# A change to a kernel

A Trainium2 kernel in raw Bass. Each change is traced through the code before it is run; then its result is given, and at the end why.

## The inputs

The reference program's inputs, by name, type and shape:

~~~text
x: float32 [4, 256, 256]
ctx_1024: float32 [4, 256, 128]
L0_xattn_in_proj_w: float32 [256, 128]
L0_xattn_conv_w: float32 [256, 4]
L0_xattn_conv_b: float32 [256]
L0_xattn_x_proj_w: float32 [40, 256]
L0_xattn_dt_proj_w: float32 [256, 8]
L0_xattn_dt_proj_b: float32 [256]
L0_xattn_A_log: float32 [256, 16]
L0_xattn_D: float32 [256]
L0_ffn_w1: float32 [1024, 256]
L0_ffn_g1: float32 [256]
L0_ffn_w2: float32 [1024, 256]
L0_ffn_g2: float32 [256]
L0_ffn_w3: float32 [256, 1024]
L0_ffn_g3: float32 [1024]
~~~

## The kernel

This version passes the check below.

~~~python
from contextlib import ExitStack
import numpy as np
import concourse.bass as bass
from concourse import mybir
ALU = mybir.AluOpType
ACT = mybir.ActivationFunctionType
AX = mybir.AxisListType.X
F32 = mybir.dt.float32
BF16 = mybir.dt.bfloat16
P = 128
B, L, DM, DI, DS, DC, DR = 4, 256, 128, 256, 16, 4, 8
D, H = 256, 1024
T = B * L
HALF = T // 2
NE = DI // P
NK = L // P
PAIRS = DS // 2
SPLIT = 3
QUAD = 32
DT_ROW = SPLIT * QUAD
XP = DT_ROW + DR
MAGIC = 12582912.0
LN_EPS, RMS_EPS, AMAX_MIN, QMAX = 1e-5, 1e-8, 1e-4, 127.0
C_CONVW, C_CONVB, C_DTB, C_ALOG, C_D, C_END = 0, 8, 10, 12, 44, 46
BANK_B, BANK_C, BANK_Y, BANK_T, BANK_GATE, BANK_UP, BANK_T2 = 0, 2, 3, 4, 5, 6, 7
def build(nc, params, ctx_t, in_w, xproj_w, dt_w, x, w1, w2, w3, g12, g3, out):
    with ExitStack() as stack:
        def sb(name, shape, dt=F32):
            return stack.enter_context(nc.sbuf_tensor(name, shape, dt))
        def sem(name):
            return stack.enter_context(nc.semaphore(name))
        ps = stack.enter_context(nc.psum_tensor("ps", [P, 8, 512], F32))
        prm = sb("prm", [P, C_END])
        ctx_sb = sb("ctx_sb", [P, T])
        inw = sb("inw", [P, DI])
        xpw = sb("xpw", [P, NE, XP])
        dtw = sb("dtw", [P, DI])
        xin = sb("xin", [P, B, NK, D])
        wraw = sb("wraw", [P, 3, 2048])
        wq = sb("wq", [P, 3, 2048], BF16)
        g12b = sb("g12b", [P, 2, D])
        g3b = sb("g3b", [P, H])
        ident = sb("ident", [P, P])
        eye = sb("eye", [DT_ROW, QUAD], BF16)
        sel = sb("sel", [DT_ROW, QUAD, P], BF16)
        ones = sb("ones", [P, P])
        negm = sb("negm", [P, 1])
        rhalf = sb("rhalf", [P, 8])
        aneg = sb("aneg", [P, NE, DS])
        dhalf = sb("dhalf", [P, NE])
        xc = sb("xc", [P, NE, T])
        tmp = sb("tmp", [P, NE, T])
        u2 = sb("u2", [P, NE, T])
        ex = sb("ex", [P, NE, T])
        lo = sb("lo", [P, NE, T])
        pos = sb("pos", [P, NE, T])
        delta = sb("delta", [P, NE, T])
        du = sb("du", [P, NE, T])
        xd = sb("xd", [XP, T])
        parts = sb("parts", [DT_ROW, T], BF16)
        rest = sb("rest", [DT_ROW, HALF])
        mid = sb("mid", [DT_ROW, HALF], BF16)
        decay = sb("decay", [P, 2, 2, NE, L])
        bu = sb("bu", [P, 2, 2, NE, L])
        state = sb("state", [P, 2, 2, NE, L])
        hc = sb("hc", [P, 2, 2, NE, L])
        crow = sb("crow", [P, 2, 2, L])
        zst = sb("zst", [P, 8, 6])
        zmv = sb("zmv", [P, 8, 2])
        zr = sb("zr", [P, 8])
        zb = sb("zb", [P, 8])
        wsum = sb("wsum", [P, 3])
        ws = sb("ws", [P, 8, 3])
        yd = sb("yd", [P, NE, L])
        x1 = sb("x1", [P, NK, D])
        st = sb("st", [P, NK, 6])
        mv = sb("mv", [P, NK, 2])
        vs = sb("vs", [P, NK])
        rr = sb("rr", [P, NK])
        amax = sb("amax", [P, NK, 2])
        am = sb("am", [P, NK, 2])
        rcp = sb("rcp", [P, NK, 2])
        fq = sb("fq", [P, NK, 2])
        c1 = sb("c1", [P, NK])
        c2 = sb("c2", [P, NK])
        cc = sb("cc", [P, NK])
        ccsq = sb("ccsq", [P, NK])
        xq = sb("xq", [P, NK, 4, P], BF16)
        gt = sb("gt", [P, 2, 512])
        pm = sb("pm", [P, 512])
        hsq = sb("hsq", [P, H], BF16)
        ssq = sb("ssq", [P, NK])
        ms = sb("ms", [P, NK])
        r3 = sb("r3", [P, NK])
        rr3 = sb("rr3", [P, NK])
        amax3 = sb("amax3", [P, NK])
        am3 = sb("am3", [P, NK])
        rcp3 = sb("rcp3", [P, NK])
        f3 = sb("f3", [P, NK])
        so = sb("so", [P, NK])
        hqt = sb("hqt", [P, 8, P], BF16)
        ob = sb("ob", [P, NK, D])
        zhalf = ex[:].rearrange("p e (c l) -> p (e c) l", l=L)
        sz = pos[:].rearrange("p e (c l) -> p (e c) l", l=L)
        tq = xc[:, 0, :].rearrange("p (k g d) -> p k g d", k=NK, g=2)
        hb = tmp
        hg = lo
        names = """ld_params ld_ctx ld_proj ld_x ld_w ld_g consts eye_ready sel_ready proj_done conv_init
        conv_tap u_tanh u_done xdbl_done xd_done split_step split_done dtpre_done abs_done softplus_exp
        relu_done lo_step lo_done ln_done delta_step delta_done du_done alog_exp aneg_done
        zst_done zmv_done zscale_step zscale_done zhalf_done ztanh_done sz_done
        wabs_done wtotal_done ws_step winv_done wln_in wln_done wat_done wtanh_done wq_done
        bcast_b bcast_c decay_done bmul_done scan_done crow_done hc_done y_done
        gate_add gate_done yt_done x1_done st_done mv_done vs_done rr_done centred amax_done am_done
        rcp_done fq_done c1_done cc_step cc_done tq_done tqt_done xq_done ab_done gtanh_done pm_done hid_done
        ssq_done hg_done ms_done r3_done rr3_done amax3_done am3_done rcp3_done f3_done hq_done hqt_ps
        hqt_done o_done out_done""".split()
        s = {n: sem(n) for n in names}
        stored = [sem(f"stored{k}") for k in range(NK)]
        block = stack.enter_context(nc.Block())
        @block.sync
        def _(sp):
            sp.dma_start(prm[:], params).then_inc(s["ld_params"], 16)
            sp.dma_start(inw[:], in_w).then_inc(s["ld_ctx"], 16)
            sp.dma_start(ctx_sb[:], ctx_t).then_inc(s["ld_ctx"], 16)
            sp.dma_start(xpw[:], xproj_w.rearrange("(e p) r -> p e r", p=P)).then_inc(s["ld_proj"], 16)
            sp.dma_start(dtw[DT_ROW:XP, :], dt_w).then_inc(s["ld_proj"], 16)
            for n, w in enumerate((w1, w2, w3)):
                sp.dma_start(wraw[:, n, :].rearrange("p (k o) -> p k o", o=w.shape[1]),
                             w.rearrange("(k p) o -> p k o", p=P)).then_inc(s["ld_w"], 16)
            sp.dma_start(xin[:], x.rearrange("b (k p) d -> p b k d", p=P)).then_inc(s["ld_x"], 16)
            sp.dma_start(g12b[:], g12.partition_broadcast(P)).then_inc(s["ld_g"], 16)
            sp.dma_start(g3b[:], g3.partition_broadcast(P)).then_inc(s["ld_g"], 16)
            for b in range(B):
                for k in range(NK):
                    sp.wait_ge(s["out_done"], NK * b + k + 1)
                    sp.dma_start(out[b, k * P:(k + 1) * P, :], ob[:, k, :]).then_inc(stored[k], 16)
            for k in range(NK):
                sp.wait_ge(stored[k], 16 * B)
        @block.tensor
        def _(pe):
            pe.wait_ge(s["ld_ctx"], 32)
            for h in range(2):
                for e in range(NE):
                    pe.matmul(ps[:, 2 * h + e, :], inw[:, e * P:(e + 1) * P], ctx_sb[:, h * HALF:(h + 1) * HALF],
                              start=True, stop=True).then_inc(s["proj_done"], 1)
            pe.wait_ge(s["ld_proj"], 32)
            for h in range(2):
                pe.wait_ge(s["u_done"], NE * (h + 1))
                for e in range(NE):
                    last = pe.matmul(ps[0:XP, 4 + h, :], xpw[:, e, :], u2[:, e, h * HALF:(h + 1) * HALF],
                                     start=e == 0, stop=e == NE - 1)
                last.then_inc(s["xdbl_done"], 1)
            for h in range(2):
                pe.wait_ge(s["xd_done"], h + 1)
                for e in range(NE):
                    pe.matmul(ps[:, 2 * h + e, :], dtw[DT_ROW:XP, e * P:(e + 1) * P],
                              xd[DT_ROW:XP, h * HALF:(h + 1) * HALF], start=True, stop=True
                              ).then_inc(s["dtpre_done"], 1)
            pe.wait_ge(s["wabs_done"], 3)
            pe.wait_ge(s["consts"], 3)
            pe.matmul(ps[:, 6, 0:3], ones[:], wsum[:], start=True, stop=True).then_inc(s["wtotal_done"], 1)
            def spread_b(g):
                b, j = divmod(g, PAIRS)
                if g >= 2:
                    pe.wait_ge(s["bmul_done"], g - 1)
                for n in range(2):
                    last = pe.matmul(ps[:, BANK_B + g % 2, n * L:(n + 1) * L], sel[:, 2 * j + n, :],
                                     parts[:, b * L:(b + 1) * L], start=True, stop=True)
                last.then_inc(s["bcast_b"], 1)
            def spread_c(g):
                b, j = divmod(g, PAIRS)
                if g >= 1:
                    pe.wait_ge(s["crow_done"], g)
                for n in range(2):
                    last = pe.matmul(ps[:, BANK_C, n * L:(n + 1) * L], sel[:, DS + 2 * j + n, :],
                                     parts[:, b * L:(b + 1) * L], start=True, stop=True)
                last.then_inc(s["bcast_c"], 1)
            def sum_states(g):
                b, j = divmod(g, PAIRS)
                pe.wait_ge(s["hc_done"], g + 1)
                if j == 0 and b:
                    pe.wait_ge(s["gate_add"], b)
                for n in range(2):
                    last = pe.matmul(ps[:, BANK_Y, :], ident[:], hc[:, g % 2, n].rearrange("p e l -> p (e l)"),
                                     start=j == 0 and n == 0, stop=j == PAIRS - 1 and n == 1)
                last.then_inc(s["y_done"], 1)
            def gate_up(b, k, hh):
                m = 2 * (NK * b + k) + hh
                pe.wait_ge(s["xq_done"], NK * b + k + 1)
                if m:
                    pe.wait_ge(s["hid_done"], m)
                for g, bank in ((0, BANK_GATE), (1, BANK_UP)):
                    for kt in range(2):
                        last = pe.matmul(ps[:, bank, :], xq[:, k, 2 * g + kt, :],
                                         wq[:, g, kt * H + hh * 512:kt * H + hh * 512 + 512],
                                         start=kt == 0, stop=kt == 1)
                last.then_inc(s["ab_done"], 1)
            def down(b, k):
                i = NK * b + k
                pe.wait_ge(s["hq_done"], i + 1)
                for r in range(2):
                    pe.wait_ge(s["hqt_done"], 2 * i + r)
                    for c in range(4):
                        at = (4 * r + c) * P
                        last = pe.transpose(ps[:, BANK_T2, c * P:(c + 1) * P], hg[:, k, at:at + P], ident[:])
                    last.then_inc(s["hqt_ps"], 1)
                pe.wait_ge(s["hqt_done"], 2 * i + 2)
                if k:
                    pe.wait_ge(s["out_done"], i)
                for c in range(8):
                    last = pe.matmul(ps[:, BANK_T, 0:D], hqt[:, c, :], wq[:, 2, c * D:(c + 1) * D],
                                     start=c == 0, stop=c == 7)
                last.then_inc(s["o_done"], 1)
            def ffn(b, slot):
                if slot == 0:
                    pe.wait_ge(s["gate_done"], b + 1)
                    if b:
                        pe.wait_ge(s["out_done"], NK * b)
                    for k in range(NK):
                        for e in range(NE):
                            last = pe.transpose(ps[:, BANK_T, k * D + e * P:k * D + (e + 1) * P],
                                                yd[:, e, k * P:(k + 1) * P], ident[:])
                    last.then_inc(s["yt_done"], 1)
                if slot == 2:
                    for k, bank in ((0, BANK_T), (1, BANK_T2)):
                        pe.wait_ge(s["tq_done"], NK * b + k + 1)
                        if k == 0:
                            pe.wait_ge(s["x1_done"], b + 1)
                        elif b:
                            pe.wait_ge(s["hqt_done"], 2 * NK * b)
                        for c in range(4):
                            last = pe.transpose(ps[:, bank, c * P:(c + 1) * P],
                                                tq[:, k, c // 2, (c % 2) * P:(c % 2) * P + P], ident[:])
                        last.then_inc(s["tqt_done"], 1)
                if slot == 3:
                    if b == 0:
                        pe.wait_ge(s["wq_done"], 3)
                    gate_up(b, 0, 0)
                if slot == 4:
                    gate_up(b, 0, 1)
                    gate_up(b, 1, 0)
                if slot == 5:
                    gate_up(b, 1, 1)
                if slot == 6:
                    down(b, 0)
                if slot == 7:
                    down(b, 1)
            pe.wait_ge(s["sel_ready"], 1)
            pe.wait_ge(s["split_done"], 2)
            pe.wait_ge(s["relu_done"], 4)
            for g in range(3):
                if g < 2:
                    spread_b(g)
                    spread_c(g)
                else:
                    spread_b(g)
            for g in range(B * PAIRS):
                b, j = divmod(g, PAIRS)
                if g + 3 < B * PAIRS:
                    spread_b(g + 3)
                if g + 2 < B * PAIRS:
                    spread_c(g + 2)
                sum_states(g)
                if b:
                    ffn(b - 1, j)
            for j in range(PAIRS):
                ffn(B - 1, j)
        @block.scalar
        def _(act):
            act.wait_ge(s["ld_params"], 16)
            act.activation(aneg[:].rearrange("p e n -> p (e n)"), prm[:, C_ALOG:C_D], ACT.Exp
                           ).then_inc(s["alog_exp"], 1)
            for h in range(2):
                for e in range(NE):
                    act.wait_ge(s["proj_done"], 2 * h + e + 1)
                    act.activation(xc[:, e, h * HALF:(h + 1) * HALF], ps[:, 2 * h + e, :], ACT.Identity,
                                   bias=prm[:, C_CONVB + e:C_CONVB + e + 1],
                                   scale=prm[:, C_CONVW + 4 * e + 3:C_CONVW + 4 * e + 4]).then_inc(s["conv_init"], 1)
            for h in range(2):
                for e in range(NE):
                    act.wait_ge(s["conv_tap"], 3 * (2 * h + e + 1))
                    act.activation(tmp[:, e, h * HALF:(h + 1) * HALF], xc[:, e, h * HALF:(h + 1) * HALF],
                                   ACT.Tanh, scale=0.5).then_inc(s["u_tanh"], 1)
            for h in range(2):
                act.wait_ge(s["xdbl_done"], h + 1)
                act.activation(xd[:, h * HALF:(h + 1) * HALF], ps[0:XP, 4 + h, :], ACT.Copy, scale=0.5
                               ).then_inc(s["xd_done"], 1)
            for n in range(3):
                act.wait_ge(s["ld_w"], 48)
                act.activation(wq[:, n, :], wraw[:, n, :], ACT.Abs, accum_out=wsum[:, n:n + 1]
                               ).then_inc(s["wabs_done"], 1)
            act.wait_ge(s["u_done"], 4)
            for i in range(4):
                h, e = divmod(i, 2)
                act.wait_ge(s["dtpre_done"], i + 1)
                half = slice(h * HALF, (h + 1) * HALF)
                act.activation(tmp[:, e, half], ps[:, i, :], ACT.Abs,
                               bias=prm[:, C_DTB + e:C_DTB + e + 1]).then_inc(s["abs_done"], 1)
                act.activation(pos[:, e, half], ps[:, i, :], ACT.Relu,
                               bias=prm[:, C_DTB + e:C_DTB + e + 1]).then_inc(s["relu_done"], 1)
                act.wait_ge(s["abs_done"], i + 1)
                act.activation(ex[:, e, half], tmp[:, e, half], ACT.Exp, scale=-1.0
                               ).then_inc(s["softplus_exp"], 1)
            act.wait_ge(s["softplus_exp"], 4)
            for h in range(2):
                act.activation(tmp[:, :, h * HALF:(h + 1) * HALF], ex[:, :, h * HALF:(h + 1) * HALF], ACT.Ln,
                               bias=1.0).then_inc(s["ln_done"], 1)
            act.wait_ge(s["wln_in"], 1)
            act.activation(ws[:, 4, :], ws[:, 3, :], ACT.Ln).then_inc(s["wln_done"], 1)
            def decays(g):
                b, j = divmod(g, PAIRS)
                if g == 0:
                    act.wait_ge(s["aneg_done"], 1)
                    act.wait_ge(s["consts"], 3)
                if j == 0 and b in (0, 2):
                    act.wait_ge(s["delta_done"], b // 2 + 1)
                if g >= 2:
                    act.wait_ge(s["scan_done"], g - 1)
                for n in range(2):
                    for e in range(NE):
                        last = act.activation(decay[:, g % 2, n, e, 1:L], delta[:, e, b * L + 1:(b + 1) * L],
                                              ACT.Exp, scale=aneg[:, e, 2 * j + n:2 * j + n + 1])
                last.then_inc(s["decay_done"], 1)
            def copy_c(g):
                act.wait_ge(s["bcast_c"], g + 1)
                if g >= 2:
                    act.wait_ge(s["hc_done"], g - 1)
                act.activation(crow[:, g % 2].rearrange("p n l -> p (n l)"), ps[:, BANK_C, :], ACT.Copy
                               ).then_inc(s["crow_done"], 1)
            def gate_tanh(b, k, hh):
                m = 2 * (NK * b + k) + hh
                act.wait_ge(s["ab_done"], m + 1)
                if k == 0 and hh == 0:
                    act.wait_ge(s["c1_done"], b + 1)
                if m >= 2:
                    act.wait_ge(s["pm_done"], m - 1)
                act.activation(gt[:, m % 2, :], ps[:, BANK_GATE, :], ACT.Tanh, scale=c1[:, k:k + 1]
                               ).then_inc(s["gtanh_done"], 1)
            def square(b, k):
                i = NK * b + k
                act.wait_ge(s["hid_done"], 2 * (i + 1))
                if i:
                    act.wait_ge(s["ssq_done"], i)
                if b:
                    act.wait_ge(s["ms_done"], i - 1)
                act.activation(hsq[:], hb[:, k, :], ACT.Square, scale=float(H) ** -0.5,
                               accum_out=ssq[:, k:k + 1]).then_inc(s["ssq_done"], 1)
            def copy_hq(b, k):
                i = NK * b + k
                for r in range(2):
                    act.wait_ge(s["hqt_ps"], 2 * i + r + 1)
                    if i:
                        act.wait_ge(s["o_done"], i)
                    act.activation(hqt[:, 4 * r:4 * r + 4, :].rearrange("p c t -> p (c t)"), ps[:, BANK_T2, :],
                                   ACT.Identity, bias=negm[:, 0:1]).then_inc(s["hqt_done"], 1)
            def ffn(b, slot):
                if slot == 4:
                    for k, bank in ((0, BANK_T), (1, BANK_T2)):
                        act.wait_ge(s["tqt_done"], NK * b + k + 1)
                        if b:
                            act.wait_ge(s["ab_done"], 4 * b)
                        act.activation(xq[:, k].rearrange("p c t -> p (c t)"), ps[:, bank, :], ACT.Identity,
                                       bias=negm[:, 0:1]).then_inc(s["xq_done"], 1)
                    gate_tanh(b, 0, 0)
                if slot == 5:
                    gate_tanh(b, 0, 1)
                    gate_tanh(b, 1, 0)
                if slot == 6:
                    gate_tanh(b, 1, 1)
                    square(b, 0)
                if slot == 7:
                    square(b, 1)
                    copy_hq(b, 0)
                if slot == 8:
                    copy_hq(b, 1)
            for g in range(B * PAIRS):
                b, j = divmod(g, PAIRS)
                decays(g)
                copy_c(g)
                if b == 0:
                    if j == 0:
                        act.wait_ge(s["zscale_done"], 1)
                        act.wait_ge(s["delta_done"], 2)
                    act.activation(sz[:, j, :], xin[:].rearrange("p b k d -> p (b k) d")[:, j, :], ACT.Tanh,
                                   bias=zb[:, j:j + 1], scale=zr[:, j:j + 1]).then_inc(s["ztanh_done"], 1)
                    if 1 <= j <= 3:
                        if j == 1:
                            act.wait_ge(s["winv_done"], 1)
                        act.activation(wraw[:, j - 1, :], wraw[:, j - 1, :], ACT.Tanh,
                                       scale=ws[:, 1, j - 1:j]).then_inc(s["wtanh_done"], 1)
                if b >= 2:
                    ffn(b - 2, j + PAIRS)
                if b:
                    ffn(b - 1, j)
            ffn(B - 2, PAIRS)
            for j in range(PAIRS + 1):
                ffn(B - 1, j)
        @block.gpsimd
        def _(pool):
            pool.memset(ident[:], 0.0).then_inc(s["eye_ready"], 1)
            pool.memset(eye[:], 0.0).then_inc(s["eye_ready"], 1)
            pool.memset(ones[:], 1.0).then_inc(s["consts"], 1)
            pool.memset(decay[:, :, :, :, 0:1], 0.0).then_inc(s["consts"], 1)
            pool.wait_ge(s["eye_ready"], 2)
            pool.affine_select(out=ident[:], in_=ident[:], compare_op=ALU.not_equal, fill=1.0, base=0,
                               pattern=[[-1, P]], channel_multiplier=1).then_inc(s["consts"], 1)
            for q in range(SPLIT):
                pool.wait_ge(s["eye_ready"], 2 + q)
                pool.affine_select(out=eye[:], in_=eye[:], compare_op=ALU.not_equal, fill=1.0,
                                   base=-QUAD * q, pattern=[[-1, QUAD]], channel_multiplier=1
                                   ).then_inc(s["eye_ready"], 1)
            pool.wait_ge(s["eye_ready"], 2 + SPLIT)
            pool.tensor_copy(sel[:], eye[:].unsqueeze(2).broadcast_to([DT_ROW, QUAD, P])
                             ).then_inc(s["sel_ready"], 1)
            pool.wait_ge(s["zmv_done"], 8)
            pool.memset(rhalf[:], -0.5).then_inc(s["zscale_step"], 1)
            pool.tensor_scalar(zr[:], zmv[:, :, 1], LN_EPS, None, ALU.add).then_inc(s["zscale_step"], 1)
            pool.wait_ge(s["zscale_step"], 2)
            pool.tensor_tensor(zb[:], zr[:], rhalf[:], ALU.pow).then_inc(s["zscale_step"], 1)
            pool.wait_ge(s["zscale_step"], 3)
            pool.tensor_scalar(zr[:], zb[:], 0.5, None, ALU.mult).then_inc(s["zscale_step"], 1)
            pool.wait_ge(s["zscale_step"], 4)
            pool.tensor_tensor(zb[:], zr[:], zmv[:, :, 0], ALU.mult).then_inc(s["zscale_step"], 1)
            pool.wait_ge(s["zscale_step"], 5)
            pool.tensor_scalar(zb[:], zb[:], -1.0, None, ALU.mult).then_inc(s["zscale_done"], 1)
            def times_c(g):
                pool.wait_ge(s["scan_done"], g + 1)
                pool.wait_ge(s["crow_done"], g + 1)
                if g >= 2:
                    pool.wait_ge(s["y_done"], g - 1)
                pool.tensor_tensor(hc[:, g % 2], state[:, g % 2],
                                   crow[:, g % 2].unsqueeze(2).broadcast_to([P, 2, NE, L]), ALU.mult
                                   ).then_inc(s["hc_done"], 1)
            def hidden_g(b, k):
                i = NK * b + k
                pool.wait_ge(s["hid_done"], 2 * (i + 1))
                if b:
                    pool.wait_ge(s["hqt_ps"], 2 * (i - 1))
                pool.tensor_tensor(hg[:, k, :], hb[:, k, :], g3b[:], ALU.mult).then_inc(s["hg_done"], 1)
            def hidden_rms(b, k):
                i = NK * b + k
                kk = slice(k, k + 1)
                pool.wait_ge(s["ssq_done"], i + 1)
                pool.wait_ge(s["cc_done"], b + 1)
                pool.tensor_scalar(ms[:, kk], ssq[:, kk], ccsq[:, kk], RMS_EPS, ALU.mult, ALU.add
                                   ).then_inc(s["ms_done"], 1)
                pool.wait_ge(s["ms_done"], i + 1)
                pool.tensor_tensor(r3[:, kk], ms[:, kk], rhalf[:, 0:1], ALU.pow).then_inc(s["r3_done"], 1)
                pool.wait_ge(s["r3_done"], i + 1)
                pool.tensor_tensor(rr3[:, kk], r3[:, kk], cc[:, kk], ALU.mult).then_inc(s["rr3_done"], 1)
            def ffn(b, slot):
                if slot == 1:
                    pool.wait_ge(s["mv_done"], b + 1)
                    pool.tensor_scalar(vs[:], mv[:, :, 1], 1.0 + RMS_EPS, LN_EPS * RMS_EPS, ALU.mult, ALU.add
                                       ).then_inc(s["vs_done"], 1)
                    pool.wait_ge(s["vs_done"], b + 1)
                    pool.tensor_tensor(rr[:], vs[:], rhalf[:, 0:NK], ALU.pow).then_inc(s["rr_done"], 1)
                if slot == 2:
                    pool.wait_ge(s["c1_done"], b + 1)
                    if b == 0:
                        pool.wait_ge(s["wat_done"], 1)
                    pool.tensor_scalar(c2[:], am[:, :, 1], ws[:, 7, 1:2], None, ALU.mult).then_inc(s["cc_step"], 1)
                    pool.wait_ge(s["cc_step"], 2 * b + 1)
                    pool.tensor_tensor(cc[:], c1[:], c2[:], ALU.mult).then_inc(s["cc_step"], 1)
                    pool.wait_ge(s["cc_step"], 2 * b + 2)
                    pool.tensor_tensor(ccsq[:], cc[:], cc[:], ALU.mult).then_inc(s["cc_done"], 1)
                if slot == 5:
                    hidden_g(b, 0)
                    hidden_rms(b, 0)
                if slot == 6:
                    hidden_g(b, 1)
                    hidden_rms(b, 1)
            for g in range(B * PAIRS):
                b, j = divmod(g, PAIRS)
                times_c(g)
                if b == 0:
                    if j == 0:
                        pool.wait_ge(s["delta_done"], 2)
                        pool.wait_ge(s["zscale_done"], 1)
                    pool.tensor_scalar(zhalf[:, j, :], xin[:].rearrange("p b k d -> p (b k) d")[:, j, :],
                                       zr[:, j:j + 1], zb[:, j:j + 1], ALU.mult, ALU.add
                                       ).then_inc(s["zhalf_done"], 1)
                if b:
                    ffn(b - 1, j)
            for j in range(PAIRS):
                ffn(B - 1, j)
        @block.vector
        def _(dve):
            for i in range(4):
                h, e = divmod(i, 2)
                dve.wait_ge(s["conv_init"], i + 1)
                acc = xc[:, e, h * HALF:(h + 1) * HALF].rearrange("p (b l) -> p b l", l=L)
                src = ps[:, i, :].rearrange("p (b l) -> p b l", l=L)
                for back in range(1, DC):
                    w = C_CONVW + DC * e + DC - 1 - back
                    if back > 1:
                        dve.wait_ge(s["conv_tap"], 3 * i + back - 1)
                    dve.scalar_tensor_tensor(out=acc[:, :, back:L], in0=src[:, :, 0:L - back],
                                             scalar=prm[:, w:w + 1], in1=acc[:, :, back:L], op0=ALU.mult,
                                             op1=ALU.add).then_inc(s["conv_tap"], 1)
            for i in range(4):
                h, e = divmod(i, 2)
                half = slice(h * HALF, (h + 1) * HALF)
                dve.wait_ge(s["u_tanh"], i + 1)
                dve.scalar_tensor_tensor(out=u2[:, e, half], in0=tmp[:, e, half], scalar=1.0,
                                         in1=xc[:, e, half], op0=ALU.add, op1=ALU.mult).then_inc(s["u_done"], 1)
            dve.wait_ge(s["alog_exp"], 1)
            dve.tensor_scalar(aneg[:], aneg[:], -1.0, None, ALU.mult).then_inc(s["aneg_done"], 1)
            dve.tensor_scalar(dhalf[:], prm[:, C_D:C_END], 0.5, None, ALU.mult)
            dve.memset(negm[:], -MAGIC)
            for h in range(2):
                half = slice(h * HALF, (h + 1) * HALF)
                dve.wait_ge(s["xd_done"], h + 1)
                dve.tensor_copy(parts[:, half], xd[0:DT_ROW, half]).then_inc(s["split_step"], 1)
                dve.wait_ge(s["split_step"], 4 * h + 1)
                dve.tensor_tensor(rest[:], xd[0:DT_ROW, half], parts[:, half], ALU.subtract
                                  ).then_inc(s["split_step"], 1)
                dve.wait_ge(s["split_step"], 4 * h + 2)
                dve.tensor_copy(mid[:], rest[:]).then_inc(s["split_step"], 1)
                dve.wait_ge(s["split_step"], 4 * h + 3)
                dve.tensor_copy(parts[QUAD:2 * QUAD, half], mid[QUAD:2 * QUAD, :]).then_inc(s["split_step"], 1)
                dve.tensor_tensor(parts[2 * QUAD:3 * QUAD, half], rest[2 * QUAD:3 * QUAD, :],
                                  mid[2 * QUAD:3 * QUAD, :], ALU.subtract).then_inc(s["split_done"], 1)
                dve.wait_ge(s["split_done"], h + 1)
            dve.wait_ge(s["ld_x"], 16)
            rows = xin[:].rearrange("p b k d -> p (b k) d")
            for i in range(8):
                dve.bn_stats(zst[:, i, :], rows[:, i, :]).then_inc(s["zst_done"], 1)
            for i in range(8):
                dve.wait_ge(s["zst_done"], i + 1)
                dve.bn_aggr(zmv[:, i, :], zst[:, i, :]).then_inc(s["zmv_done"], 1)
            for i in range(4):
                h, e = divmod(i, 2)
                half = slice(h * HALF, (h + 1) * HALF)
                dve.wait_ge(s["softplus_exp"], i + 1)
                dve.tensor_scalar(lo[:, e, half], ex[:, e, half], 1.0, None, ALU.add).then_inc(s["lo_step"], 1)
                dve.wait_ge(s["lo_step"], i + 1)
                dve.scalar_tensor_tensor(out=lo[:, e, half], in0=lo[:, e, half], scalar=-1.0,
                                         in1=ex[:, e, half], op0=ALU.add, op1=ALU.subtract
                                         ).then_inc(s["lo_done"], 1)
            dve.wait_ge(s["wtotal_done"], 1)
            dve.tensor_scalar(ws[:, 0, :], ps[:, 6, 0:3], 1.0 / (H * D), None, ALU.mult).then_inc(s["ws_step"], 1)
            dve.wait_ge(s["ws_step"], 1)
            dve.tensor_scalar(ws[:, 5, :], ws[:, 0, :], RMS_EPS, None, ALU.add).then_inc(s["ws_step"], 1)
            dve.tensor_scalar(ws[:, 2, :], ws[:, 0, :], -1.0, 1.0, ALU.mult, ALU.add).then_inc(s["ws_step"], 1)
            dve.wait_ge(s["ws_step"], 3)
            dve.reciprocal(ws[:, 1, :], ws[:, 5, :]).then_inc(s["winv_done"], 1)
            dve.reciprocal(ws[:, 6, :], ws[:, 2, :]).then_inc(s["ws_step"], 1)
            dve.wait_ge(s["ws_step"], 4)
            dve.scalar_tensor_tensor(out=ws[:, 2, :], in0=ws[:, 0, :], scalar=2.0, in1=ws[:, 6, :],
                                     op0=ALU.mult, op1=ALU.mult).then_inc(s["ws_step"], 1)
            dve.wait_ge(s["ws_step"], 5)
            dve.tensor_scalar(ws[:, 3, :], ws[:, 2, :], 1.0, None, ALU.add).then_inc(s["wln_in"], 1)
            dve.wait_ge(s["wln_in"], 1)
            dve.scalar_tensor_tensor(out=ws[:, 5, :], in0=ws[:, 3, :], scalar=-1.0, in1=ws[:, 2, :],
                                     op0=ALU.add, op1=ALU.subtract).then_inc(s["ws_step"], 1)
            dve.reciprocal(ws[:, 6, :], ws[:, 3, :]).then_inc(s["ws_step"], 1)
            dve.wait_ge(s["ws_step"], 7)
            dve.tensor_tensor(ws[:, 5, :], ws[:, 5, :], ws[:, 6, :], ALU.mult).then_inc(s["ws_step"], 1)
            for h in range(2):
                half = slice(h * HALF, (h + 1) * HALF)
                dve.wait_ge(s["ln_done"], h + 1)
                dve.wait_ge(s["lo_done"], 2 * (h + 1))
                dve.tensor_tensor(lo[:, :, half], tmp[:, :, half], lo[:, :, half], ALU.subtract
                                  ).then_inc(s["delta_step"], 1)
                dve.wait_ge(s["delta_step"], h + 1)
                dve.wait_ge(s["relu_done"], 2 * (h + 1))
                dve.tensor_tensor(delta[:, :, half], lo[:, :, half], pos[:, :, half], ALU.add
                                  ).then_inc(s["delta_done"], 1)
                dve.wait_ge(s["delta_done"], h + 1)
                dve.scalar_tensor_tensor(out=du[:, :, half], in0=u2[:, :, half], scalar=0.5,
                                         in1=delta[:, :, half], op0=ALU.mult, op1=ALU.mult
                                         ).then_inc(s["du_done"], 1)
            dve.wait_ge(s["wln_done"], 1)
            dve.wait_ge(s["ws_step"], 8)
            dve.tensor_tensor(ws[:, 6, :], ws[:, 4, :], ws[:, 5, :], ALU.subtract).then_inc(s["ws_step"], 1)
            dve.wait_ge(s["ws_step"], 9)
            dve.tensor_scalar(ws[:, 7, 1:3], ws[:, 6, 1:3], 0.5 / QMAX, None, ALU.mult)
            dve.tensor_scalar(ws[:, 7, 0:1], ws[:, 6, 0:1], 0.25 / QMAX, None, ALU.mult).then_inc(s["wat_done"], 1)
            def times_b(g):
                b, j = divmod(g, PAIRS)
                if j == 0 and b in (0, 2):
                    dve.wait_ge(s["du_done"], b // 2 + 1)
                dve.wait_ge(s["bcast_b"], g + 1)
                if g >= 2:
                    dve.wait_ge(s["scan_done"], g - 1)
                row = ps[:, BANK_B + g % 2, :].rearrange("p (n l) -> p n l", l=L)
                dve.tensor_tensor(bu[:, g % 2], row.unsqueeze(2).broadcast_to([P, 2, NE, L]),
                                  du[:, :, b * L:(b + 1) * L].unsqueeze(1).broadcast_to([P, 2, NE, L]),
                                  ALU.mult).then_inc(s["bmul_done"], 1)
            def scan(g):
                dve.wait_ge(s["decay_done"], g + 1)
                dve.wait_ge(s["bmul_done"], g + 1)
                if g >= 2:
                    dve.wait_ge(s["hc_done"], g - 1)
                dve.tensor_tensor_scan(state[:, g % 2].rearrange("p n e l -> p (n e l)"),
                                       decay[:, g % 2].rearrange("p n e l -> p (n e l)"),
                                       bu[:, g % 2].rearrange("p n e l -> p (n e l)"), 0.0,
                                       ALU.mult, ALU.add).then_inc(s["scan_done"], 1)
            def hidden(b, k, hh):
                m = 2 * (NK * b + k) + hh
                dve.wait_ge(s["gtanh_done"], m + 1)
                if m:
                    dve.wait_ge(s["hid_done"], m)
                dve.scalar_tensor_tensor(out=pm[:], in0=gt[:, m % 2, :], scalar=1.0, in1=ps[:, BANK_GATE, :],
                                         op0=ALU.add, op1=ALU.mult).then_inc(s["pm_done"], 1)
                dve.wait_ge(s["pm_done"], m + 1)
                if b and hh == 0:
                    dve.wait_ge(s["ssq_done"], NK * b + k - 1)
                    dve.wait_ge(s["hg_done"], NK * b + k - 1)
                dve.tensor_tensor(hb[:, k, hh * 512:(hh + 1) * 512], pm[:], ps[:, BANK_UP, :], ALU.mult
                                  ).then_inc(s["hid_done"], 1)
            def hidden_max(b, k):
                i = NK * b + k
                dve.wait_ge(s["hg_done"], i + 1)
                dve.tensor_reduce(amax3[:, k:k + 1], hg[:, k, :], AX, ALU.max, apply_absolute_value=True
                                  ).then_inc(s["amax3_done"], 1)
            def hidden_quant(b, k):
                i = NK * b + k
                kk = slice(k, k + 1)
                dve.wait_ge(s["rr3_done"], i + 1)
                dve.wait_ge(s["amax3_done"], i + 1)
                dve.tensor_scalar(am3[:, kk], amax3[:, kk], rr3[:, kk], AMAX_MIN, ALU.mult, ALU.max
                                  ).then_inc(s["am3_done"], 1)
                dve.wait_ge(s["am3_done"], i + 1)
                dve.reciprocal(rcp3[:, kk], am3[:, kk]).then_inc(s["rcp3_done"], 1)
                dve.tensor_tensor(so[:, kk], am3[:, kk], ws[:, 7, 2:3], ALU.mult)
                dve.wait_ge(s["rcp3_done"], i + 1)
                dve.tensor_scalar(f3[:, kk], rcp3[:, kk], rr3[:, kk], QMAX, ALU.mult, ALU.mult
                                  ).then_inc(s["f3_done"], 1)
                dve.wait_ge(s["f3_done"], i + 1)
                dve.tensor_scalar(hg[:, k, :], hg[:, k, :], f3[:, kk], MAGIC, ALU.mult, ALU.add
                                  ).then_inc(s["hq_done"], 1)
            def result(b, k):
                i = NK * b + k
                dve.wait_ge(s["o_done"], i + 1)
                if b:
                    dve.wait_ge(stored[k], 16 * b)
                dve.scalar_tensor_tensor(out=ob[:, k, :], in0=ps[:, BANK_T, 0:D], scalar=so[:, k:k + 1],
                                         in1=x1[:, k, :], op0=ALU.mult, op1=ALU.add).then_inc(s["out_done"], 1)
            def ffn(b, slot):
                if slot == 1:
                    dve.wait_ge(s["y_done"], PAIRS * (b + 1))
                    if b:
                        dve.wait_ge(s["yt_done"], b)
                    for e in range(NE):
                        last = dve.scalar_tensor_tensor(
                            out=yd[:, e, :], in0=u2[:, e, b * L:(b + 1) * L], scalar=dhalf[:, e:e + 1],
                            in1=ps[:, BANK_Y, e * L:(e + 1) * L], op0=ALU.mult, op1=ALU.add)
                    last.then_inc(s["gate_add"], 1)
                    dve.wait_ge(s["gate_add"], b + 1)
                    dve.wait_ge(s["sz_done"], 2 * (b + 1))
                    dve.tensor_tensor(yd[:], yd[:], sz[:, 2 * b:2 * b + 2, :], ALU.mult).then_inc(s["gate_done"], 1)
                if slot == 2:
                    dve.wait_ge(s["yt_done"], b + 1)
                    dve.tensor_tensor(x1[:].rearrange("p k d -> p (k d)"), ps[:, BANK_T, :],
                                      xin[:, b].rearrange("p k d -> p (k d)"), ALU.add).then_inc(s["x1_done"], 1)
                    dve.wait_ge(s["x1_done"], b + 1)
                    for k in range(NK):
                        last = dve.bn_stats(st[:, k, :], x1[:, k, :])
                    last.then_inc(s["st_done"], 1)
                    dve.wait_ge(s["st_done"], b + 1)
                    for k in range(NK):
                        last = dve.bn_aggr(mv[:, k, :], st[:, k, :])
                    last.then_inc(s["mv_done"], 1)
                    dve.wait_ge(s["mv_done"], b + 1)
                    if b == 0:
                        dve.wait_ge(s["ld_g"], 32)
                    for k in range(NK):
                        for g in range(2):
                            last = dve.scalar_tensor_tensor(out=tq[:, k, g, :], in0=x1[:, k, :],
                                                            scalar=mv[:, k, 0:1], in1=g12b[:, g, :],
                                                            op0=ALU.subtract, op1=ALU.mult)
                    last.then_inc(s["centred"], 1)
                    dve.wait_ge(s["centred"], b + 1)
                    dve.tensor_reduce(amax[:], tq[:], AX, ALU.max, apply_absolute_value=True
                                      ).then_inc(s["amax_done"], 1)
                if slot == 3:
                    dve.wait_ge(s["rr_done"], b + 1)
                    dve.wait_ge(s["amax_done"], b + 1)
                    for k in range(NK):
                        last = dve.tensor_scalar(am[:, k, :], amax[:, k, :], rr[:, k:k + 1], AMAX_MIN,
                                                 ALU.mult, ALU.max)
                    last.then_inc(s["am_done"], 1)
                    dve.wait_ge(s["am_done"], b + 1)
                    dve.reciprocal(rcp[:], am[:]).then_inc(s["rcp_done"], 1)
                    dve.wait_ge(s["wat_done"], 1)
                    dve.tensor_scalar(c1[:], am[:, :, 0], ws[:, 7, 0:1], None, ALU.mult).then_inc(s["c1_done"], 1)
                    dve.wait_ge(s["rcp_done"], b + 1)
                    dve.scalar_tensor_tensor(out=fq[:], in0=rcp[:], scalar=QMAX,
                                             in1=rr[:].unsqueeze(2).broadcast_to([P, NK, 2]),
                                             op0=ALU.mult, op1=ALU.mult).then_inc(s["fq_done"], 1)
                    dve.wait_ge(s["fq_done"], b + 1)
                    for k in range(NK):
                        for g in range(2):
                            last = dve.tensor_scalar(tq[:, k, g, :], tq[:, k, g, :], fq[:, k, g:g + 1], MAGIC,
                                                     ALU.mult, ALU.add)
                        last.then_inc(s["tq_done"], 1)
                if slot == 4:
                    hidden(b, 0, 0)
                if slot == 5:
                    hidden(b, 0, 1)
                    hidden(b, 1, 0)
                if slot == 6:
                    hidden(b, 1, 1)
                    hidden_max(b, 0)
                if slot == 7:
                    hidden_quant(b, 0)
                    hidden_max(b, 1)
                if slot == 8:
                    hidden_quant(b, 1)
                    result(b, 0)
                if slot == 9:
                    result(b, 1)
            times_b(0)
            for g in range(B * PAIRS):
                b, j = divmod(g, PAIRS)
                if g + 1 < B * PAIRS:
                    times_b(g + 1)
                scan(g)
                if b == 0:
                    dve.wait_ge(s["ztanh_done"], j + 1)
                    dve.wait_ge(s["zhalf_done"], j + 1)
                    dve.scalar_tensor_tensor(out=sz[:, j, :], in0=sz[:, j, :], scalar=1.0, in1=zhalf[:, j, :],
                                             op0=ALU.add, op1=ALU.mult).then_inc(s["sz_done"], 1)
                    if 2 <= j <= 4:
                        dve.wait_ge(s["wtanh_done"], j - 1)
                        dve.tensor_scalar(wq[:, j - 2, :], wraw[:, j - 2, :], MAGIC, MAGIC, ALU.add,
                                          ALU.subtract).then_inc(s["wq_done"], 1)
                if b >= 2:
                    ffn(b - 2, j + PAIRS)
                if b:
                    ffn(b - 1, j)
            ffn(B - 2, PAIRS)
            ffn(B - 2, PAIRS + 1)
            for j in range(PAIRS + 2):
                ffn(B - 1, j)
def kernel(x, ctx_1024, L0_xattn_in_proj_w, L0_xattn_conv_w, L0_xattn_conv_b, L0_xattn_x_proj_w,
           L0_xattn_dt_proj_w, L0_xattn_dt_proj_b, L0_xattn_A_log, L0_xattn_D, L0_ffn_w1, L0_ffn_g1,
           L0_ffn_w2, L0_ffn_g2, L0_ffn_w3, L0_ffn_g3):
    import concourse.bacc as bacc
    from concourse.bass_utils import run_bass_kernel_spmd
    def halves(a):
        a = np.asarray(a).reshape(NE, P, -1)
        return a.transpose(1, 0, 2).reshape(P, -1)
    xw = np.asarray(L0_xattn_x_proj_w).T
    arrays = {
        "params": np.concatenate([halves(L0_xattn_conv_w), halves(L0_xattn_conv_b), halves(L0_xattn_dt_proj_b),
                                  halves(L0_xattn_A_log), halves(L0_xattn_D)], axis=1),
        "ctx_t": np.asarray(ctx_1024).reshape(T, DM).T,
        "in_w": np.asarray(L0_xattn_in_proj_w).T,
        "xproj_w": np.concatenate([xw[:, DR:]] * SPLIT + [xw[:, :DR]], axis=1),
        "dt_w": np.asarray(L0_xattn_dt_proj_w).T,
        "x": np.asarray(x),
        "w1": np.asarray(L0_ffn_w1).T,
        "w2": np.asarray(L0_ffn_w2).T,
        "w3": np.asarray(L0_ffn_w3).T,
        "g12": np.stack([np.asarray(L0_ffn_g1), np.asarray(L0_ffn_g2)]),
        "g3": np.asarray(L0_ffn_g3),
    }
    arrays = {n: np.ascontiguousarray(a) for n, a in arrays.items()}
    nc = bacc.Bacc("TRN2", target_bir_lowering=False, num_devices=1)
    args = [nc.dram_tensor(n, a.shape, F32, kind="ExternalInput").ap() for n, a in arrays.items()]
    out = nc.dram_tensor("out", (B, L, D), F32, kind="ExternalOutput").ap()
    build(nc, *args, out)
    got = run_bass_kernel_spmd(nc, [arrays], core_ids=[0])
    return got.results[0]["out"]
~~~

## The check

Each version is built for the chip and then run in the instruction-level simulator with its race detector on. The run must end, and the outputs must be finite and agree with the reference within bounds. A version can fail by a data race, a semaphore race, a deadlock, NaN or inf, wrong values, a read of memory that it has not written, or a refusal by the build. The simulator fills memory that was never written with NaN and refuses most reads of bytes that still belong to an earlier tile. The race detector takes semaphore waits and drains, with what follows from them, as order. Queue order serves between TensorE's matmuls and transposes, except in the row-tile case below; on another engine it does not order a compute instruction's write after an earlier compute instruction's read, whatever the distance. It also counts as data races, when nothing orders them, two engines on one PSUM bank and 32-partition quadrant, reads included; two matmuls from different row tiles of one tiling mode into one bank and quadrant; and two Pool instructions in which different Q7 cores both read or both write the same 16 partitions, the cores being counted from each operand's start partition. A wait on an engine's compute instruction covers its earlier compute instructions. Most reads of SBUF or PSUM bytes last written under another tensor's name are refused, padding included.

## Change 1, to the kernel above

~~~diff
--- before.py
+++ after.py
@@ -377,7 +377,8 @@
             for g in range(B * PAIRS):
                 b, j = divmod(g, PAIRS)
                 decays(g)
-                copy_c(g)
+                if g:
+                    copy_c(g - 1)
                 if b == 0:
                     if j == 0:
                         act.wait_ge(s["zscale_done"], 1)
@@ -393,6 +394,7 @@
                     ffn(b - 2, j + PAIRS)
                 if b:
                     ffn(b - 1, j)
+            copy_c(B * PAIRS - 1)
             ffn(B - 2, PAIRS)
             for j in range(PAIRS + 1):
                 ffn(B - 1, j)
~~~

### Trace

1. Hunk 1, scalar queue loop: `copy_c(g)` after `decays(g)` becomes `copy_c(g - 1)` under `if g:`. It touches `crow[:, g % 2]`, PSUM bank 2 (`BANK_C`), and semaphores `bcast_c`, `hc_done`, `crow_done`. Hunk 2, after that loop: `copy_c(B * PAIRS - 1)`, that is `copy_c(31)`, before `ffn(B - 2, PAIRS)`. Shapes and operands are unchanged.

2. Count of copies: trips 1..31 issue `copy_c(0)`..`copy_c(30)`, and the tail issues 31. All 32 run once, in order, so `crow_done` still reaches 32, and value v still means `copy_c(v-1)` is done.

3. Is the buffer protection intact? `copy_c` carries its own waits: `bcast_c >= g+1` before reading bank 2, and `hc_done >= g-1` before overwriting the `crow` slot that `times_c(g-2)` read. The bank's next writer, `spread_c(g)`, waits `crow_done >= g`. `times_c(g)` waits `crow_done >= g+1`. These move with the function, so data order is kept.

4. Does the delay block the start? PE prologue: `spread_c(1)` needs `crow_done >= 1`, now from scalar trip 1. Scalar trip 0 runs `decays(0)`, then waits `zscale_done` and `delta_done`, both produced by Pool and Vector work before their main loops. `decays(1)` has no scan wait. `copy_c(0)` needs `bcast_c >= 1` from `spread_c(0)`, already issued. The start goes through.

5. A trip of batch 0, g=2: PE's `spread_c(4)` needs `crow_done >= 4`, which is `copy_c(3)` in scalar trip 4, after `decays(4)` with `scan_done >= 3`. `scan(2)` is in Vector trip 2 and needs only `hc_done >= 1`, `decays(2)` and `times_b(2)`. Vector trip 2 later waits `zhalf_done >= 3`, which needs Pool's `times_c(2)` and `copy_c(2)` in scalar trip 3, whose `decays(3)` needs `scan(1)`. No cycle in batch 0.

6. From batch 1 the scalar queue also runs `ffn(b - 1, j)`. New lag: PE trip g, before `sum_states(g)` and its own `ffn`, does `spread_c(g + 2)`, needing `copy_c(g+1)`. That copy now sits in scalar trip g+2, behind the scalar `ffn` of trip g+1. Before the change it sat in trip g+1, ahead of that `ffn`. Question: does a scalar `ffn` of trip g+1 need PE's `ffn` of trip g?

7. Slots 0 to 3 of the scalar `ffn` are empty, so trips 8 to 11 add no wait. PE trips 8, 9 and 10 need `copy_c(9)`, `copy_c(10)` and `copy_c(11)`, in scalar trips 10, 11 and 12, each before that trip's `ffn`. Vector slots 1 to 3 in trips 9 to 11 get `y_done`, `yt_done` and `rr_done` from earlier work, and PE slot 2 at trip 10 gets `tq_done` from Vector trip 11, whose `times_b(12)` uses `spread_b(12)` from PE trip 9. These pass.

8. PE trip g=11 (b=1, j=3): `spread_b(14)` needs `bmul_done >= 13`, `times_b(12)` in Vector trip 11, available. Then `spread_c(13)` does `pe.wait_ge(s["crow_done"], g)` with 13, so `copy_c(12)` must finish. Only after it come `sum_states(11)` and `ffn(0, 3)`, which calls `gate_up(0, 0, 0)`, the first increment of `ab_done`.

9. Scalar trip 12 (b=1, j=4): `decays(12)`, `copy_c(11)` (so `crow_done` = 12), then `ffn(0, 4)`. Its two `xq` copies pass on `tqt_done` 1 and 2. Then `gate_tanh(0, 0, 0)` has m=0 and `act.wait_ge(s["ab_done"], m + 1)`, value 1. `copy_c(12)` is in trip 13, behind this wait.

10. So PE waits for `crow_done` 13, held behind scalar's wait for `ab_done` 1, held behind PE's wait. `ab_done` is incremented only in `gate_up`, and `crow_done` only in `copy_c`. Both queues are served in program order, so no third engine can release either.

11. Remaining place: the tail `copy_c(31)` would precede `ffn(2, 8)`, with `bcast_c` 32 from PE trip 29; it is not reached.

12. Weighing: no data order is lost, while the cycle at PE trip 11 and scalar trip 12 holds on every schedule. The forecast is a deadlock in the middle of batch 1, before any output is stored.

Verdict before the run: it deadlocks (chance of passing: 2 in 100).

### Result

The version deadlocked.

~~~text
DeadlockException: Deadlock detected!
simulate(): machine quiescent with 19 timeline(s) still parked — deadlock:
  Core 0: ACT waits for PE, PE waits for ACT.
  Core 0: ACT is stuck at I-900 (EventSemaphore, just before kernel.py:338): ab_done (Sem173) is 0 and must be >= 1. PE I-249 (Matmult, kernel.py:195) would add 1, but comes 8 instructions after I-239, where PE is stuck; 15 more instructions would add to it.
  Core 0: PE is stuck at I-239 (Matmult, kernel.py:176): crow_done (Sem151) is 12 and must be >= 13. ACT I-909 (Activation, kernel.py:329) would add 1, but comes 7 instructions after I-900, where ACT is stuck; 19 more instructions would add to it.
  Core 0: DVE is stuck at I-1785 (TensorScalarPtr, kernel.py:608): gtanh_done (Sem174) is 0 and must be >= 1. ACT I-901 (Activation, kernel.py:338) would add 1, but comes 1 instruction after I-900, where ACT is stuck; 15 more instructions woul
~~~

## Trying a fix

Steps 8 to 10 name this cycle: PE I-239 waits for crow_done 13 at 12, ACT I-900 for ab_done 1 at 0. DVE's gtanh_done wait follows. spread_c must run one trip later, matching copy_c; moving only the copy forward would undo the change.

~~~diff
--- before.py
+++ after.py
@@ -251,5 +251,5 @@
             pe.wait_ge(s["relu_done"], 4)
             for g in range(3):
-                if g < 2:
+                if g < 1:
                     spread_b(g)
                     spread_c(g)
@@ -260,6 +260,6 @@
                 if g + 3 < B * PAIRS:
                     spread_b(g + 3)
-                if g + 2 < B * PAIRS:
-                    spread_c(g + 2)
+                if g + 1 < B * PAIRS:
+                    spread_c(g + 1)
                 sum_states(g)
                 if b:
~~~

PE trip g now needs copy_c(g), at the head of scalar trip g + 1, before that trip's ffn. At trip 11 it needs crow_done 12, already given. The prologue spreads row 0 and trips 0 to 30 spread 1 to 31, so 32 remain. New risk: times_c(g) and sum_states(g) now have their row spread only in PE trip g - 1; Pool waits on scalar trip g + 1, whose head needs only scan(g - 1), so no cycle appears. Chance of passing: 94 in 100.

The patched version passed the check.

The pass confirms that the shorter lead breaks the cycle and that all 32 rows are still spread; it was not run on a chip, and neither hunk ran alone. It cures the fault and keeps the delayed copy, but `spread_c` now runs one trip ahead of `sum_states`, not two. The forecast's "whose head needs only scan(g - 1)" is false: the `copy_c(g)` there also waits for `bcast_c` and, from g = 2, for `hc_done`.

## Why change 1 failed

The rule comes from the code's waits and the message: a queue stopped at a wait does not reach its later instructions. Before the change `copy_c(12)` stood in scalar trip 12 ahead of `ffn(0, 4)`, so PE was released first. A chip would hang too (not run): the Trainium skill's page "Debugging Trainium Hangs" lists an unsatisfiable set of semaphore waits as a cause.

The trace in hindsight. The forecast was right, and steps 8 to 10 decided it. Step 5 has a slip: "`decays(3)` needs `scan(1)`" is right, but "`scan(2)` is in Vector trip 2 and needs only `hc_done >= 1`, `decays(2)` and `times_b(2)`" passes over queue order: Vector trip 1 must also finish, with its `zhalf_done >= 2`, hence `copy_c(1)` in scalar trip 2, and `times_b(3)`, ahead of `scan(2)` in Vector trip 2, needs `spread_b(3)` from PE trip 0. That copy stands after `decays(2)`, which needs only `scan_done >= 1`, and PE reaches trip 0 once `copy_c(0)` in scalar trip 1 and Vector's `times_b(0)` are done, so batch 0 still goes through, and the result settles it: the run reached batch 1.

To carry over. When a change delays one engine's copy by a loop trip, recount how far ahead the partner engine waits for that copy, and check that no wait now ahead of the copy needs work queued behind the partner's wait.
